# A change to a kernel

A Trainium2 kernel in raw Bass. Each change is traced through the code before it is run; then its result is given, and at the end why.

## The inputs

From the reference program:

~~~python
kernel_name = 'mk_cond_resid_d4_seqx_r4_20ee24'
~~~

The reference program's inputs, by name, type and shape:

~~~text
x: float32 [4, 512, 512]
cond_2048: float32 [4, 512]
L0_cond_W_emb: float32 [512, 1024]
L0_cond_b_emb: float32 [1024]
L0_cond_g_norm: float32 [512]
L0_cond_W_qkv: float32 [512, 1536]
L0_cond_g_q: float32 [32]
L0_cond_g_k: float32 [32]
L0_cond_W_out: float32 [512, 512]
L1_cond_W_ih: float32 [512, 1536]
L1_cond_W_hh: float32 [512, 1536]
L1_cond_b_ih: float32 [1536]
L1_cond_b_hh: float32 [1536]
L3_cond_b: float32 [512]
~~~

## The kernel

This version passes the check below. Parts that the changes do not touch are left out, as marked.

~~~python
import math
import concourse.bass as bass
from concourse import mybir
from contextlib import ExitStack
F32 = mybir.dt.float32
BF16 = mybir.dt.bfloat16
ALU = mybir.AluOpType
ACT = mybir.ActivationFunctionType
AX = mybir.AxisListType
B, T, D, HEADS = 4, 512, 512, 16
P = 128
C = D // P
NG = 4
DH = D // HEADS
TAPS = B
PAD = TAPS - 1
TP = T + PAD
TB = T // P
NI = C * B
EPS = 1e-6
NS = C * B
R_COND, R_GN, R_B3, R_BES, R_BEH, R_BN, R_GQ, R_GK, NR = 0, 4, 5, 6, 7, 8, 9, 10, 11
def build(nc, x, vec, w_emb, w_qk, w_v, w_out, w_rz, w_n, w_hh, b_rz, out):
    with ExitStack() as ctx:
        def sb(name, shape, dt=F32):
            return ctx.enter_context(nc.sbuf_tensor(name, shape, dt))
        def sem(name):
            return ctx.enter_context(nc.semaphore(name))
        ps = ctx.enter_context(nc.psum_tensor("ps", [P, 8 * 512], F32))
        bank = [ps[:, 512 * i:512 * i + 512] for i in range(8)]
        whh = sb("whh", [P, C, 3 * D])
# ... lines 32 to 34 left out
        arena = sb("arena", [P, 36608])
        def at(first, n):
            return arena[:, first:first + n]
        used = [0]
        def take(n):
            used[0] += n
            return at(used[0] - n, n)
        w_all = take(C * 3 * D)
        wqk = w_all[:, 0:8 * D].rearrange("p (c s k n) -> p c s k n", c=C, s=2, k=C)
        wv = w_all[:, 8 * D:12 * D].rearrange("p (k n) -> p k n", k=C)
# ... lines 45 to 55 left out
        NPT = 3
# ... lines 57 to 78 left out
        PQ, PK, SS, OB = 4, 5, 6, 7
# ... lines 80 to 101 left out
        SLOT, RING, HALF = 384, 16, 8
        ring = at(19456, RING * SLOT).rearrange("p (s n) -> p s n", s=RING)
        gi_d = nc.dram_tensor("gi_d", (T // 32, B, 32, 2 * NG, P), F32).ap()
# ... lines 105 to 109 left out
        UNIT = (("n", 0), ("n", 1), (0, 0), (0, 1), ("n", 2), (1, 0), (1, 1), ("n", 3), (2, 0), (2, 1))
        FINAL, LAST_N = (PQ, PK, 0, 1), (SS, OB, PQ, PK)
        def broadcast(v):
            return v.rearrange("(a n) -> a n", a=1).broadcast_to([P, v.shape[0]])
        def gate_of(c):
            return gi_n.rearrange("p (h b c) t -> p h c b t", h=2, c=2)[:, c // 2, c % 2]
        def load_ring(e, half, first, batches=B):
            slots = slice(HALF * half, HALF * half + HALF)
            for g in range(NG):
                e.dma_start(ring[32 * g:32 * g + batches, slots, 0:2 * P],
                            gi_d[first // 32, 0:batches, first % 32:first % 32 + HALF, 2 * g:2 * g + 2, :].rearrange("b t q n -> b t (q n)")
                            ).then_inc(s_ring[half], 16)
        seq2 = at(25600, NI * TP).rearrange("p (i t) -> p i t", i=NI)
        used[0] = 33840
        def tile(shape):
            v = take(math.prod(shape[1:]))
            if len(shape) == 2:
                return v
            if len(shape) == 3:
                return v.rearrange("p (a b) -> p a b", a=shape[1])
            return v.rearrange("p (a b c) -> p a b c", a=shape[1], b=shape[2])
        NH = NI // 2
        HS = 3 * NH
        hb = tile([P, 2, 2, HS + 1])
        trn = tile([P, 2, 2, P])
        trz = tile([P, 2, 64])
        r_d0 = tile([P, 2, 2 * NH])
        pre = tile([P, 2, 2 * NH])
        z_d0 = tile([P, 2, HS])
        prd = tile([P, 8 * NI * 2 * TAPS])
        st = {n: sem(n) for n in ("s_clear", "s_open", "s_h", "s_rn", "s_z", "s_tr", "s_sig", "s_pre",
                                  "s_tanh", "s_seed_rn", "s_seed_z", "s_x3", "s_pool", "s_rzpart", "s_ataken", "s_npart", "s_nfree",
                                  "s_nseed", "s_npair")}
        s_kept = [sem("s_kept0"), sem("s_kept1")]
        s_apair = [sem("s_apair0"), sem("s_apair1")]
        RN, RZ, FA, FN = (0, 1), (2, 3), 4, 5
        N_CLEAR = 8
        def h_of(u, h):
            return hb[:, u, h, 0:HS].rearrange("p (i s) -> p i s", s=3)[:, :, 2]
        def first_rows(e, groups):
            e.wait_ge(g_take, len(UNIT) + 2)
            for g in groups:
                e.dma_start(ring[32 * g + B - 1:32 * g + B, :, 0:2 * P],
                            stg[B - 1][0:RING, 2 * P * g:2 * P * g + 2 * P]).then_inc(s_first, 16)
        def has_v(n):
            return n < 0 or (n % 4 >= 2 and n // 4 + 1 < B)
        def has_out(n):
            return n >= 4 and n % 4 < 2
        def v_of(n, i):
            return n // 4 + 1, 2 * (n % 2) + i
        def out_of(n, i):
            return n // 4 - 1, 2 * (n % 2) + i
        def has_x(n):
            return n in (1, 5, 9)
        def x_products(b):
            return C * min(b + 1, 2) + max(b - 1, 0)
        with nc.Block() as block:
            @block.sync
            def _(e):
                for c in range(0, 2):
                    e.dma_start(seq_cb[:, c, 0, PAD:TP], x[:, c, 0, :]).then_inc(l_x0[c], 16)
                e.dma_start(vecT[:].rearrange("p c r -> p (c r)"), vec).then_inc(l_vec, 16)
                e.wait_ge(l_emb[1], 16)
                for c in range(2):
                    e.dma_start(wqk[:, c].rearrange("p s k n -> p (s k n)"), w_qk[:, c, :]).then_inc(l_qk[c], 16)
                e.dma_start(wv.rearrange("p k n -> p (k n)"), w_v).then_inc(l_v, 16)
                for c in range(2, C):
                    e.dma_start(wqk[:, c].rearrange("p s k n -> p (s k n)"), w_qk[:, c, :]).then_inc(l_qk[c], 16)
                e.dma_start(seq_cb[:, :, 1, PAD:TP], x[:, :, 1, :]).then_inc(l_x[0], 16)
                e.dma_start(wout.rearrange("p k n -> p (k n)"), w_out).then_inc(l_out, 16)
                for b in range(2, B):
                    e.dma_start(seq_cb[:, :, b, PAD:TP], x[:, :, b, :]).then_inc(l_x[b - 1], 16)
                e.dma_start(whh[:].rearrange("p k n -> p (k n)"), w_hh).then_inc(s_whh, 16)
                e.wait_ge(p_v, TB * B)
                e.dma_start(w_all[:, 8 * D:12 * D], w_n).then_inc(s_wn, 16)
                for s in range(2):
                    e.wait_ge(p_proj[s], NS)
                e.dma_start(w_all[:, 0:8 * D], w_rz).then_inc(s_wih, 16)
                for s in range(2):
                    e.wait_ge(d_n[s], NS)
                e.dma_start(bias_rz, broadcast(b_rz[0:2 * D])).then_inc(g_bias, 16)
                e.dma_start(bias_hh, broadcast(b_rz[2 * D:4 * D])).then_inc(g_bias, 16)
                for b in range(B - 1):
                    e.wait_ge(g_take, UNIT.index((b, 1)) + 1)
                    for q in range(P // 32):
                        e.dma_start(gi_d[q, b].rearrange("t j n -> t (j n)"), stg[b][32 * q:32 * q + 32]).then_inc(g_store[b], 16)
                e.wait_ge(g_clear, 1)
                for g in range(NG):
                    v = b_rz[4 * D + P * g:4 * D + P * g + P]
                    e.dma_start(ring[32 * g:32 * g + B, :, 2 * P:SLOT],
                                v.rearrange("(a s n) -> a s n", a=1, s=1).broadcast_to([B, RING, P])).then_inc(s_bhn, 16)
                for b in range(B - 1):
                    e.wait_ge(g_store[b], P // 32 * 16)
                for half in range(2):
                    load_ring(e, half, HALF * half, B - 1)
                e.wait_ge(s_bhn, NG * 16)
                e.wait_ge(s_whh, 16)
                first_rows(e, (0, 1))
            @block.gpsimd
            def _(e):
                def wait(sem_, n):
                    e.wait_ge(sem_, n)
                    e.sem_inc(s_apart, 1)
                def add_shift(b):
                    for c in range(C):
                        wait(d_xn, C * b + c + 1)
                        e.tensor_scalar(xnT[:, c], xnT[:, c], modT[:, 1, c, b:b + 1], 0.0, ALU.add, ALU.add
                                        ).then_inc(g_xn, 1)
                def add_first(n):
                    wait(a_exp, 8 * n + 4)
                    if n:
                        wait(p_sum, n)
                    e.tensor_tensor(acc, pT[:, (4 * n) % NPT], pT[:, (4 * n + 1) % NPT], ALU.add).then_inc(g_acc, 1)
                def add_third(n):
                    wait(g_acc, 3 * n + 1)
                    wait(a_exp, 8 * n + 6)
                    e.tensor_tensor(acc, acc, pT[:, (4 * n + 2) % NPT], ALU.add).then_inc(g_acc, 1)
                def add_last(n):
                    wait(g_acc, 3 * n + 2)
                    wait(a_exp, 8 * n + 8)
                    e.tensor_tensor(acc, acc, pT[:, (4 * n + 3) % NPT], ALU.add).then_inc(g_acc, 1)
                def add_squares(b):
                    wait(a_xsq, C * b + C)
                    e.tensor_tensor(xsq[:, 0:2], xsq[:, 0:2], xsq[:, 2:4], ALU.add).then_inc(g_xsq, 1)
                    wait(g_xsq, 2 * b - 3)
                    e.tensor_tensor(xsq[:, 0], xsq[:, 0], xsq[:, 1], ALU.add).then_inc(g_xsq, 1)
                e.memset(ident[:], 0.0).then_inc(g_const, 1)
                wait(g_const, 1)
                e.affine_select(out=ident[:], in_=ident[:], compare_op=ALU.not_equal, fill=1.0, base=0,
                                pattern=[[-1, P]], channel_multiplier=1).then_inc(g_const, 1)
                e.memset(seq[:, :, 0:PAD], 0.0).then_inc(g_const, 1)
                for n in range(NS):
                    add_first(n)
                    if has_x(n):
                        add_shift(n // 4 + 1)
                    add_third(n)
                    if n and has_x(n + 1):
                        add_squares((n + 1) // 4 + 1)
                    if n + 1 < NS:
                        add_last(n)
            @block.scalar
            def _(e):
                def squares_x(b):
                    if b:
                        e.wait_ge(l_x[b - 1], 16)
                        e.wait_ge(p_xs, x_products(b - 1))
                    for c in range(C):
                        if b == 0:
                            e.wait_ge(l_x0[c], 16)
                        e.activation(xsq[:, c], seq_cb[:, c, b, PAD:TP], ACT.Square).then_inc(a_xsq, 1)
                def rms_x(b):
                    e.wait_ge(p_xs, x_products(b))
                    if b:
                        e.wait_ge(d_xn, C * b)
                    e.activation(rxb, bank[SS], ACT.Ln, bias=eps[:], scale=1.0 / D).then_inc(a_rx, 1)
                    e.wait_ge(a_rx, 2 * b + 1)
                    e.activation(rxb, rxb, ACT.Exp, scale=-0.5).then_inc(a_rx, 1)
                def keep(s, n):
                    e.wait_ge(p_proj[s], n + 1)
                    if n:
                        e.wait_ge(d_n[s], n)
                    e.activation(raw[:, s], bank[PQ + s], ACT.Copy).then_inc(a_raw[s], 1)
                    if n:
                        e.wait_ge(p_norm[s], n)
                    e.activation(sqb[:, s], bank[PQ + s], ACT.Square).then_inc(a_sq[s], 1)
                def rms(s, n):
                    e.wait_ge(p_norm[s], n + 1)
                    e.activation(rnb[:, s], bank[SS], ACT.Ln, bias=eps[:], scale=1.0 / DH).then_inc(a_ln[s], 1)
                    e.wait_ge(a_ln[s], n + 1)
                    e.activation(rnb[:, s], rnb[:, s], ACT.Exp, scale=-0.5).then_inc(a_rn[s], 1)
                def values(n, i):
                    b, t = v_of(n, i)
                    e.wait_ge(p_v, TB * b + t + 1)
                    if b >= 2:
                        e.wait_ge(p_pv, 4 * C * (b - 1))
                    e.activation(v_nat[:, b % 2, t], bank[PQ + i], ACT.Copy).then_inc(a_v, 1)
                def tops(n):
                    e.wait_ge(p_top, n + 1)
                    e.activation(mT[:], bank[SS], ACT.Copy).then_inc(a_top, 1)
                def exponentials(n, j):
                    i = 4 * n + j
                    if i >= NPT:
                        e.wait_ge(p_pv, i - NPT + 1)
                        m, k = divmod(i - NPT, 4)
                        e.wait_ge(g_acc, 3 * m + max(k, 1))
                    for h in range(2):
                        e.wait_ge(p_st, 2 * i + h + 1)
                        e.activation(pT[:, i % NPT, 2 * h:2 * h + 2].rearrange("p g t -> p (g t)"),
                                     ps[:, 1024 * h:1024 * h + 1024], ACT.Exp).then_inc(a_exp, 1)
                def invert(n):
                    e.wait_ge(p_sum, n + 1)
                    if n:
                        e.wait_ge(d_o, n)
                    e.activation(rsum, bank[SS], ACT.Ln).then_inc(a_lsum, 1)
                    e.wait_ge(a_lsum, n + 1)
                    e.activation(rsum, rsum, ACT.Exp, scale=-1.0).then_inc(a_rsum, 1)
# ... lines 306 to 366 left out
                def scale_x(b):
                    e.wait_ge(a_rx, 2 * b + 2)
                    if b:
                        for s in range(2):
                            e.wait_ge(p_proj[s], C * b)
                        e.wait_ge(p_v, TB * b)
                    for c in range(C):
                        e.scalar_tensor_tensor(xnT[:, c], seq_cb[:, c, b, PAD:TP], modT[:, 0, c, b:b + 1], rxb,
                                               ALU.mult, ALU.mult).then_inc(d_xn, 1)
                def norm(s, n):
                    g = (gqs[:], vecT[:, 0, R_GK:R_GK + 1])[s]
                    e.wait_ge(a_rn[s], n + 1)
                    if n >= 3:
                        e.wait_ge(p_st, 8 * (n - 3) + 8)
                    e.scalar_tensor_tensor((qT, kT)[s][:, n % 3], raw[:, s], g, rnb[:, s], ALU.mult, ALU.mult
                                           ).then_inc(d_n[s], 1)
                def maxima(n, j):
                    e.wait_ge(p_s, 4 * n + j + 1)
                    for h in range(2):
                        e.tensor_reduce(top[:, n % 2, NG * j + 2 * h:NG * j + 2 * h + 2],
                                        ps[:, 1024 * h:1024 * h + 1024].rearrange("p (g n) -> p g n", g=2),
                                        AX.X, ALU.max).then_inc(d_max, 1)
                def split(n):
                    m = top[:, n % 2].rearrange("p (t g) -> p t g", t=TB)
                    th = top_h[:].rearrange("p t (g i) -> p t g i", g=NG)
                    e.wait_ge(d_max, 8 * n + 8)
                    if n:
                        e.wait_ge(p_top, n)
                    e.tensor_scalar(th[:, :, :, 0], m, -1.0, None, ALU.mult).then_inc(d_hi, 1)
                    e.wait_ge(d_hi, n + 1)
                    e.scalar_tensor_tensor(th[:, :, :, 1], m, -1.0, th[:, :, :, 0], ALU.mult, ALU.subtract
                                           ).then_inc(d_top, 1)
                def heads_out(n):
                    b, c = divmod(n, C)
                    e.wait_ge(a_rsum, n + 1)
                    if b >= 2:
                        e.wait_ge(p_out, C * (b - 1))
                    e.tensor_tensor(oT[:, b % 2, c], bank[OB], rsum, ALU.mult).then_inc(d_o, 1)
                def add_out(n, i):
                    b, c = out_of(n, i)
                    e.wait_ge(p_out, C * b + c + 1)
                    e.tensor_tensor(seq_cb[:, c, b, PAD:TP], seq_cb[:, c, b, PAD:TP], bank[PQ + i], ALU.add
                                    ).then_inc(d_out, 1)
                def take(u):
                    e.wait_ge(g_unit, u + 1)
                    b, q = UNIT[u]
                    if b == "n":
                        e.tensor_copy(n_early[:, q].rearrange("p b t -> p (b t)"), bank[PQ + u % 2][:, 0:3 * P]
                                      ).then_inc(g_take, 1)
                    else:
                        if b == 2 and q == 0:
                            e.wait_ge(g_store[0], P // 32 * 16)
                        part = slice(D * q, D * q + D)
                        e.tensor_tensor(stg[b][:, part], bank[PQ + u % 2], bias_rz[:, part], ALU.add).then_inc(g_take, 1)
                def sum_biases():
                    e.wait_ge(g_bias, 32)
                    e.tensor_tensor(bias_rz, bias_rz, bias_hh, ALU.add).then_inc(g_sum, 1)
                    e.wait_ge(g_sum, 1)
# ... lines 425 to 525 left out
            def _(e):
                def product(dst, w, v, start, stop):
                    for g in range(NG):
                        rows = slice(32 * g, 32 * g + 32)
                        last = e.matmul(dst[rows], w[:, rows], v, start=start, stop=stop)
                    return last
                def sums_x(b):
                    if b == 0:
                        e.wait_ge(d_const, 4)
                    else:
                        e.wait_ge(a_top, 4 * (b - 1) + 2)
                    if b < 2:
                        for k in range(C):
                            e.wait_ge(a_xsq, C * b + k + 1)
                            product(bank[SS], ones[:], xsq[:, k], k == 0, k == C - 1).then_inc(p_xs, 1)
                    else:
                        e.wait_ge(g_xsq, 2 * b - 2)
                        product(bank[SS], ones[:], xsq[:, 0], True, True).then_inc(p_xs, 1)
# ... lines 544 to 560 left out
                def free(e, m, i, n):
                    if i == 1 and m in (-1, 0):
                        e.wait_ge(a_v, 2 if m else TB)
                    elif m >= -2 and has_v(m):
                        b, t = v_of(m, i)
                        e.wait_ge(a_v, TB * b + t + 1)
                    elif has_out(m):
                        b, c = out_of(m, i)
                        e.wait_ge(d_out, C * b + c + 1)
                    elif n >= 1:
                        e.wait_ge(a_sq[i], n)
# ... lines 572 to 614 left out
                def tile_x(n, i, chunks):
                    if has_v(n):
                        value_tile(n, i, chunks)
                    elif has_out(n):
                        out_tile(n, i, chunks)
# ... lines 620 to 651 left out
                def out_last(c, chunks):
                    for k in chunks:
                        if k == 0 and c < 2:
                            e.wait_ge(g_take, len(UNIT) - 1 + c)
                        if k == 0 and c >= 2:
                            e.wait_ge(a_exp, 8 * NS)
                        if k == C - 1:
                            e.wait_ge(d_o, NS)
                        done = product(bank[FINAL[c]], wout[:, k, P * c:P * c + P], oT[:, (B - 1) % 2, k], k == 0, k == C - 1)
                    if C - 1 in chunks:
                        done.then_inc(p_out, 1)
# ... lines 663 to 675 left out
                def turn_tops(n):
                    if n + 1 < NS:
                        e.wait_ge(a_ln[1], n + 2)
                    else:
                        e.wait_ge(a_lsum, n - 1)
                    e.wait_ge(d_top, n + 1)
                    for t in range(TB):
                        last = product(bank[SS][:, P * t:P * t + P], top_h[:, t], ident_h[:], True, True)
                    last.then_inc(p_top, 1)
# ... lines 685 to 713 left out
                def sums(n):
                    e.wait_ge(a_top, min(n + 2, NS))
                    if has_x(n + 1):
                        e.wait_ge(a_rx, 2 * ((n + 1) // 4 + 1) + 1)
                    e.wait_ge(g_acc, 3 * n + (3 if n + 1 < NS else 2))
                    terms = [acc] if n + 1 < NS else [acc, pT[:, (4 * n + 3) % NPT]]
                    for i, src in enumerate(terms):
                        for g in range(NG):
                            last = e.matmul(bank[SS][32 * g:32 * g + 32], ones[:, 0:32], src[:, g], start=i == 0,
                                            stop=i + 1 == len(terms))
                    last.then_inc(p_sum, 1)
                def weigh_late(n, j):
                    if j >= 2:
                        weigh(n, j - 2)
                    elif n:
                        weigh(n - 1, j + 2)
                        if j:
                            sums(n - 1)
# ... lines 732 to 734 left out
                for k in range(C):
                    e.wait_ge(l_emb[k], 16)
                    for G in range(NG):
                        last = e.matmul(bank[PQ][32 * G:32 * G + B, 0:256], vecT[:, k, 0:B], wemb[:, k, :, G, :],
                                        start=k == 0, stop=k == C - 1)
                last.then_inc(p_emb, 1)
                e.wait_ge(d_turn, 1)
                project(0, 0, range(C))
# ... lines 743 to 816 left out
        AW, NW = 114, 55
        CW = 2 * NW
        RZ_AT = [min(AW * j, 2 * D - AW) for j in range(-(-2 * D // AW))]
        N_AT = [min(a, T - NW) for a in range(P, T, NW)]
        RZ_BLOCKS = [(g, first) for g in range(P // 32, T // 32) for first in RZ_AT]
        N_BLOCKS = [(first, c, b) for first in N_AT for c in range(C) for b in (0, 2)]
        BODIES = 2 * len(N_BLOCKS)
        NRZ = len(RZ_BLOCKS)
# ... lines 825 to 831 left out
        NB, POOL_OPS, END_OPS = 8, 8, 15
# ... lines 833 to 835 left out
        def conv_part(i, held=prd):
            return held[:, wide * i:wide * i + wide].rearrange("p (i s) -> p i s", s=NB)
        def along(v):
            return v.rearrange("p (i s) -> p i s", s=1).broadcast_to([P, NI, NB])
        def conv_product(e, src, k, t, held=prd):
            return e.tensor_tensor(conv_part(k, held), along(tap[:, k]), src[:, :, bass.ds(t + k, NB)], ALU.mult)
        def conv_add(e, dst, a, b, held=prd):
            return e.tensor_tensor(conv_part(dst, held), conv_part(a, held), conv_part(b, held), ALU.add)
        stores = [(P * i, P, 4 * j, 4) for i in range(TB - 1) for j in range(4)]
        stores += [(T - P, 64, 0, NI), (T - 64, 32, 0, NI), (T - 32, 32, 0, NI)]
        def store(e, first, n, item, items):
            if first + n < T:
                e.wait_ge(st["s_pool"], POOL_OPS * ((first + n) // NB) + 2)
            else:
                e.wait_ge(s_end, END_OPS)
                e.wait_ge(st["s_pool"], POOL_OPS * (T // NB - 1) + 2)
            e.dma_start(out[:, item:item + items, first:first + n], seq[:, item:item + items, first:first + n]).then_inc(s_store, 16)
        with nc.Block() as block:
            @block.sync
            def _(e):
# ... lines 856 to 867 left out
                def bring_n(r):
                    first, c, b = N_BLOCKS[r // 2]
                    e.dma_start(n_fixed, wn[:, 2 * (r % 2):2 * (r % 2) + 2, P * c:P * c + P]).then_inc(st["s_npair"], 16)
                    for i in range(2):
                        e.dma_start(n_moving[:, i].rearrange("p (b t) -> p b t", b=2),
                                    seq_cb[:, 2 * (r % 2) + i, b:b + 2, PAD + first:PAD + first + NW]).then_inc(st["s_npair"], 16)
                def keep(q):
                    e.wait_ge(st["s_ataken"], q + 2)
                    g, first = RZ_BLOCKS[q]
                    skip = RZ_AT[-2] + AW - first if first == RZ_AT[-1] else 0
                    rows = gi_d[g].rearrange("b t j n -> (b t) (j n)")
                    e.dma_start(rows[:, first + skip:first + AW], blk[:, q % 2, skip:AW]).then_inc(s_kept[q % 2], 16)
                def next_half(first):
                    if first % 32 == 0 and first >= P:
                        done = len(RZ_AT) * (first // 32 - P // 32 + 1)
                        for i in range(2):
                            e.wait_ge(s_kept[i], 16 * (1 + (done + 1 - i) // 2))
                    e.wait_ge(st["s_seed_z"], 2 * (first - HALF))
                    load_ring(e, first // HALF % 2, first)
                for i in range(2):
# ... lines 888 to 895 left out
                for q in range(T // 4):
# ... lines 897 to 899 left out
                    if q < BODIES:
                        if q + 1 < BODIES:
                            for v in range(2):
                                e.wait_ge(st["s_rzpart"], 2 * q + v + 1)
                                bring_rz(q + 1, v)
                            e.wait_ge(st["s_npart"], q + 1)
                            bring_n(q + 1)
                        if q < NRZ:
                            keep(q)
                    if step > P and step % P in (16, 20, 24, 28):
                        store(e, *stores[4 * (step // P - 1) + (step % P - 16) // 4])
                e.wait_ge(st["s_seed_z"], 2 * T)
                e.sem_inc(s_ring[0], 16 * NG)
                for s in stores[4 * (TB - 1):]:
                    store(e, *s)
                e.wait_ge(s_store, 16 * len(stores))
            @block.vector
            def _(e):
                def step(t, u):
                    def count(v):
                        return v if isinstance(v, int) else e.snap(v)
                    half = (count(2 * t + 1), count(2 * t + 2))
                    h4 = count(2 * t + 4)
                    n_at = (count(6 * t + 2), count(6 * t + 5))
                    now = count(t + PAD)
                    def turn_rn(h):
                        e.wait_ge(st["s_rn"], half[h])
                        for q in range(2):
                            e.transpose(trn[:, h, q].rearrange("p (i c s) -> p c i s", c=2, s=2)[:, :, :, 0],
                                        bank[RN[h]][:, 64 * q:64 * q + 64].rearrange("p (c i) -> p c i", c=2)
                                        ).then_inc(st["s_tr"], 1)
                    def turn_z(h):
                        e.wait_ge(st["s_z"], half[h])
                        e.transpose(trz[:, h].rearrange("p (i c) -> p c i", c=2),
                                    bank[RZ[h]][:, 0:64].rearrange("p (c i) -> p c i", c=2)
                                    ).then_inc(st["s_tr"], 1)
                    def scan_n(h):
                        e.wait_ge(st["s_tr"], n_at[h])
                        e.wait_ge(st["s_sig"], half[h])
                        e.tensor_tensor_scan(pre[:, h], r_d0[:, h], trn[:, h, 1, 0:2 * NH], 0.0,
                                             ALU.mult, ALU.add).then_inc(st["s_pre"], 1)
                    def scan_h(h):
                        e.wait_ge(st["s_tanh"], half[h])
                        e.tensor_tensor_scan(hb[:, 1 - u, h, 0:HS], z_d0[:, h], hb[:, u, h, 1:HS + 1], 0.0,
                                             ALU.mult, ALU.add).then_inc(st["s_h"], 1)
                    turn_rn(0)
                    turn_z(0)
                    scan_n(0)
                    turn_rn(1)
                    scan_h(0)
                    turn_z(1)
                    scan_n(1)
                    scan_h(1)
                    e.wait_ge(st["s_h"], h4)
                    x_now = seq[:, :, bass.ds(now, 1)].rearrange("p (h c b) t -> p h c (b t)", h=2, c=2)
                    e.tensor_tensor(x_now, x_now,
                                    hb[:, 1 - u, :, 0:HS].rearrange("p h (b c s) -> p h c b s", c=2, s=3)[:, :, :, :, 2],
                                    ALU.add).then_inc(st["s_x3"], 1)
                def take_rz(q):
                    e.wait_ge(st["s_rzpart"], 2 * q + 2)
                    if q >= NRZ:
                        e.sem_inc(st["s_ataken"], 1)
                        return
                    first = RZ_BLOCKS[q][1]
                    e.wait_ge(s_kept[q % 2], 16 * (1 + q // 2))
                    e.tensor_tensor(blk[:, q % 2], bank[FA][:, 0:AW], bias_rz[:, first:first + AW], ALU.add
                                    ).then_inc(st["s_ataken"], 1)
                def seed_n(r):
                    if r:
                        e.wait_ge(st["s_nfree"], r)
                    c = N_BLOCKS[r][1]
                    e.tensor_copy(bank[FN][:, 0:CW], vecT[:, c, R_BN:R_BN + 1].broadcast_to([P, CW])).then_inc(st["s_nseed"], 2)
                def take_n(r):
                    first, c, b = N_BLOCKS[r]
                    e.wait_ge(st["s_npart"], 2 * r + 2)
                    e.tensor_copy(gate_of(c)[:, b:b + 2, first:first + NW], bank[FN][:, 0:CW].rearrange("p (b t) -> p b t", b=2)
                                  ).then_inc(st["s_nfree"], 1)
                e.wait_ge(st["s_clear"], N_CLEAR)
                e.sem_inc(st["s_h"], 2)
                e.sem_inc(st["s_ataken"], 1)
# ... lines 980 to 991 left out
                t, done = T - NB, s_end
                e.wait_ge(st["s_pool"], POOL_OPS * (T // NB - 2) + 5)
                e.wait_ge(st["s_x3"], T)
                for src in (seq, seq2):
                    n = 0 if src is seq else 7
                    for k in range(TAPS):
                        conv_product(e, src, k, t, ended).then_inc(done, 1)
                    e.wait_ge(done, n + 2)
                    conv_add(e, 4, 0, 1, ended).then_inc(done, 1)
# ... lines 1001 to 1004 left out
                        e.tensor_tensor(seq2[:, :, t + PAD:T + PAD], conv_part(4, ended), conv_part(5, ended), ALU.add).then_inc(done, 1)
                        e.wait_ge(done, n + 7)
                    else:
                        conv_add(e, 4, 4, 5, ended).then_inc(done, 1)
                        e.wait_ge(done, n + 7)
                        e.tensor_tensor(seq[:, :, t:T], conv_part(4, ended), along(b3x[:]), ALU.add).then_inc(done, 1)
            @block.scalar
            def _(e):
                e.wait_ge(st["s_clear"], N_CLEAR)
                n_in = trn[:, :, 1, 0:2 * NH].rearrange("p h (i s) -> p h i s", s=2)[:, :, :, 1]
                def bring(t):
                    e.activation(n_in, gi_n[:, :, bass.ds(t, 1)].rearrange("p (h i) a -> p h (i a)", h=2), ACT.Copy)
                def seed_rn(h, s):
                    e.activation(bank[RN[h]][:, 0:P].rearrange("p (q n) -> p q n", q=2),
                                 at(19456 + SLOT * s + 64 * h, 512).rearrange("p (q w) -> p q w", q=2)[:, :, 0:64], ACT.Copy).then_inc(st["s_seed_rn"], 1)
                def seed_z(h, s):
                    e.activation(bank[RZ[h]][:, 0:64], ring[:, s, P + 64 * h:P + 64 * h + 64], ACT.Copy
                                 ).then_inc(st["s_seed_z"], 1)
                e.wait_ge(s_ring[0], 16 * NG)
                e.wait_ge(s_first, 16 * NG)
                for h in range(2):
                    seed_rn(h, 0)
                for h in range(2):
                    seed_z(h, 0)
                bring(0)
                with e.Fori(0, T // RING) as it:
                    for v in range(RING):
                        u = v % 2
                        t = it * RING + v
                        s = (v + 1) % RING
                        half = (e.snap(2 * t + 1), e.snap(2 * t + 2))
                        turned = [e.snap(6 * t + i) for i in range(1, 7)]
                        following = e.snap(t + 1)
                        def reset(h):
                            e.wait_ge(st["s_tr"], turned[3 * h])
                            e.activation(r_d0[:, h].rearrange("p (i s) -> p i s", s=2)[:, :, 1],
                                         trn[:, h, 0, 0:2 * NH].rearrange("p (i s) -> p i s", s=2)[:, :, 0],
                                         ACT.Sigmoid).then_inc(st["s_sig"], 1)
                        def update(h):
                            e.wait_ge(st["s_tr"], turned[3 * h + 2])
                            e.activation(z_d0[:, h].rearrange("p (i s) -> p i s", s=3)[:, :, 2], trz[:, h, 0:NH],
                                         ACT.Sigmoid)
                        def new(h):
                            e.wait_ge(st["s_pre"], half[h])
                            e.activation(hb[:, u, h, 1:HS + 1].rearrange("p (i s) -> p i s", s=3)[:, :, 0:3:2],
                                         pre[:, h].rearrange("p (i s) -> p i s", s=2)[:, :, 1:2].broadcast_to([P, NH, 2]),
                                         ACT.Tanh).then_inc(st["s_tanh"], 1)
                        if s % HALF == 0:
                            e.wait_ge(s_ring[s // HALF], (it + (1 if s else 2)) * (16 * NG))
                        reset(0)
                        e.wait_ge(st["s_tr"], turned[1])
                        seed_rn(0, s)
                        update(0)
                        new(0)
                        reset(1)
                        e.wait_ge(st["s_tr"], turned[4])
                        seed_rn(1, s)
                        update(1)
                        new(1)
                        seed_z(0, s)
                        seed_z(1, s)
                        bring(following)
            @block.tensor
            def _(e):
                wv = whh[:].rearrange("p c (q G n) -> p c q G n", q=3, G=NG)
                rn, z = slice(0, 3, 2), slice(1, 2)
                def products(u, dst, gates, h, k2):
                    n = len(range(3)[gates]) * 64
                    for k in (2 * k2, 2 * k2 + 1):
                        hv = h_of(u, k // 2).rearrange("p (b c) -> p b c", c=2)[:, :, k % 2]
                        for G in range(NG):
                            last = e.matmul(bank[dst[h]][32 * G:32 * G + B, 0:n], hv, wv[:, k, gates, G, 64 * h:64 * h + 64],
                                            start=False, stop=k2 == 1 and k == C - 1, skip_group_check=True)
                    return last
                def count(v):
                    return v if isinstance(v, int) else e.snap(v)
                def begin(t, u):
                    half = (count(2 * t + 1), count(2 * t + 2))
                    e.wait_ge(st["s_h"], half[0])
                    e.wait_ge(st["s_seed_rn"], half[0])
                    products(u, RN, rn, 0, 0)
                    e.wait_ge(st["s_seed_rn"], half[1])
                    products(u, RN, rn, 1, 0)
                def end(t, u):
                    half = (count(2 * t + 1), count(2 * t + 2))
                    e.wait_ge(st["s_h"], half[1])
                    products(u, RN, rn, 0, 1).then_inc(st["s_rn"], 1)
                    e.wait_ge(st["s_seed_z"], half[0])
                    products(u, RZ, z, 0, 0)
                    products(u, RZ, z, 0, 1).then_inc(st["s_z"], 1)
                    products(u, RN, rn, 1, 1).then_inc(st["s_rn"], 1)
                    e.wait_ge(st["s_seed_z"], half[1])
                    products(u, RZ, z, 1, 0)
                    products(u, RZ, z, 1, 1).then_inc(st["s_z"], 1)
                def chunk_rz(k, columns):
                    for g in range(NG):
                        rows = slice(32 * g, 32 * g + 32)
                        last = e.matmul(bank[FA][rows, columns], a_fixed[:, k, rows], a_moving[:, k, columns],
                                        start=k == 0, stop=k == C - 1, skip_group_check=True)
                    return last
                def chunk_n(k, columns):
                    for g in range(NG):
                        rows = slice(32 * g, 32 * g + 32)
                        last = e.matmul(bank[FN][rows, columns], n_fixed[:, k, rows], n_moving[:, k, columns],
                                        start=False, stop=k == 1, skip_group_check=True)
                    return last
                def part(v, q):
                    every, first, second = slice(0, AW), slice(0, AW // 2), slice(AW // 2, AW)
                    if v == 0:
                        e.wait_ge(st["s_ataken"], e.snap(q + 1))
                        e.wait_ge(s_apair[0], e.snap(q * 32 + 32))
                        chunk_rz(0, every)
                        chunk_rz(1, first)
                    elif v == 1:
                        chunk_rz(1, second).then_inc(st["s_rzpart"], 1)
                        e.wait_ge(s_apair[1], e.snap(q * 32 + 32))
                        chunk_rz(2, every)
                    elif v == 2:
                        chunk_rz(3, every).then_inc(st["s_rzpart"], 1)
                        e.wait_ge(st["s_nseed"], e.snap(q + 1))
                        e.wait_ge(st["s_npair"], e.snap(q * 48 + 48))
                        chunk_n(0, slice(0, NW))
                    else:
                        chunk_n(0, slice(NW, CW))
                        chunk_n(1, slice(0, CW)).then_inc(st["s_npart"], 1)
                e.wait_ge(st["s_clear"], N_CLEAR)
                begin(0, 0)
                with e.Fori(0, BODIES) as it:
# ... lines 1133 to 1141 left out
            def _(e):
                e.wait_ge(st["s_clear"], N_CLEAR)
                s = st["s_pool"]
                def wait(sem_, n):
                    e.wait_ge(sem_, n)
                    e.sem_inc(s_apart, 1)
                def batch(it, t, finish):
                    def let_in(m):
                        wait(st["s_x3"], it * NB + NB + m)
                    def made(n):
                        wait(s, it * POOL_OPS + n)
                    let_in(0)
                    if finish:
                        made(0)
                        conv_add(e, 6, 6, 7)
                    conv_product(e, seq, 0, t).then_inc(s, 1)
                    let_in(1)
                    if finish:
                        made(1)
                        e.tensor_tensor(seq[:, :, bass.ds(t - NB, NB)], conv_part(6), conv_part(3), ALU.add)
                    conv_product(e, seq, 1, t).then_inc(s, 1)
                    let_in(2)
                    made(2)
                    conv_product(e, seq, 2, t)
                    conv_product(e, seq, 3, t).then_inc(s, 1)
                    let_in(3)
                    made(3)
                    conv_add(e, 4, 0, 1)
                    conv_add(e, 5, 2, 3).then_inc(s, 1)
                    let_in(4)
                    made(4)
                    e.tensor_tensor(seq2[:, :, bass.ds(t + PAD, NB)], conv_part(4), conv_part(5), ALU.add).then_inc(s, 1)
                    let_in(5)
                    made(5)
                    conv_product(e, seq2, 0, t)
                    conv_product(e, seq2, 1, t).then_inc(s, 1)
                    let_in(6)
                    made(6)
                    conv_product(e, seq2, 2, t)
                    e.tensor_tensor(conv_part(6), conv_part(0), along(b3x[:]), ALU.add).then_inc(s, 1)
                    let_in(7)
                    made(7)
                    conv_product(e, seq2, 3, t)
                    conv_add(e, 7, 1, 2).then_inc(s, 1)
                batch(0, 0, False)
                with e.Fori(1, T // NB - 1) as it:
                    batch(it, e.snap(it * NB), True)
                n = POOL_OPS * (T // NB - 1)
                wait(st["s_x3"], T)
                wait(s, n)
                conv_add(e, 6, 6, 7).then_inc(s, 1)
                wait(s, n + 1)
                e.tensor_tensor(seq[:, :, T - 2 * NB:T - NB], conv_part(6), conv_part(3), ALU.add).then_inc(s, 1)
                wait(s, n + 2)
_INS = ['x', 'cond_2048', 'L0_cond_W_emb', 'L0_cond_b_emb', 'L0_cond_g_norm', 'L0_cond_W_qkv', 'L0_cond_g_q',
        'L0_cond_g_k', 'L0_cond_W_out', 'L1_cond_W_ih', 'L1_cond_W_hh', 'L1_cond_b_ih', 'L1_cond_b_hh', 'L3_cond_b']
def kernel(**inputs):
# ... lines 1199 to 1202 left out
    def rows(w):
        return w.reshape(C, P, -1).transpose(1, 0, 2)
    def by_group(w):
        return w.reshape(-1, w.shape[-1] // D, C, NG, DH).transpose(0, 1, 3, 2, 4).reshape(w.shape)
    def rz_blocks(w):
        return by_group(w).reshape(-1, 2, NG, P).transpose(0, 2, 1, 3).reshape(w.shape)
    def by_feature(v):
        return v.reshape(C, P).T
    def by_head(g):
        return np.broadcast_to(np.tile(g, NG)[:, None], (P, C))
# ... lines 1213 to 1231 left out
    for name, a in laid.items():
        a = np.ascontiguousarray(a)
        arrays[f"in_{name}"] = a
        args.append(nc.dram_tensor(f"in_{name}", a.shape, mybir.dt.from_np(a.dtype), kind="ExternalInput").ap())
    args.append(nc.dram_tensor("out_0", (P, NI, T), F32, kind="ExternalOutput").ap())
# ... lines 1237 to 1240 left out
~~~

## The check

Each version is built for the chip and then run in the instruction-level simulator with its race detector on. The run must end, and the outputs must be finite and agree with the reference within bounds. A version can fail by a data race, a semaphore race, a deadlock, NaN or inf, wrong values, a read of memory that it has not written, or a refusal by the build. The simulator fills memory that was never written with NaN and refuses most reads of bytes that still belong to an earlier tile.

## Change 1, to the kernel above

~~~diff
--- before.py
+++ after.py
@@ -137,12 +137,15 @@
         pre = tile([P, 2, 2 * NH])
         z_d0 = tile([P, 2, HS])
         prd = tile([P, 8 * NI * 2 * TAPS])
-        st = {n: sem(n) for n in ("s_clear", "s_open", "s_h", "s_rn", "s_z", "s_tr", "s_sig", "s_pre",
-                                  "s_tanh", "s_seed_rn", "s_seed_z", "s_x3", "s_pool", "s_rzpart", "s_ataken", "s_npart", "s_nfree",
-                                  "s_nseed", "s_npair")}
+        st = {n: sem(n) for n in ("s_clear", "s_h", "s_r", "s_z", "s_n", "s_tr", "s_tz", "s_tn", "s_sig", "s_zs", "s_pre",
+                                  "s_tanh", "s_seed_r", "s_seed_z", "s_seed_n", "s_x3", "s_pool", "s_rzpart", "s_ataken",
+                                  "s_npart", "s_nfree", "s_nseed", "s_npair")}
         s_kept = [sem("s_kept0"), sem("s_kept1")]
         s_apair = [sem("s_apair0"), sem("s_apair1")]
-        RN, RZ, FA, FN = (0, 1), (2, 3), 4, 5
+        FA, FN = 4, 5
+        gate_r = (bank[0][:, 0:64], bank[1][:, 0:64])
+        gate_n = (bank[0][:, 64:128], bank[2][:, 0:64])
+        gate_z = (bank[1][:, 64:128], bank[3][:, 0:64])
         N_CLEAR = 8
         def h_of(u, h):
             return hb[:, u, h, 0:HS].rearrange("p (i s) -> p i s", s=3)[:, :, 2]
@@ -920,35 +923,37 @@
                         return v if isinstance(v, int) else e.snap(v)
                     half = (count(2 * t + 1), count(2 * t + 2))
                     h4 = count(2 * t + 4)
-                    n_at = (count(6 * t + 2), count(6 * t + 5))
                     now = count(t + PAD)
-                    def turn_rn(h):
-                        e.wait_ge(st["s_rn"], half[h])
-                        for q in range(2):
-                            e.transpose(trn[:, h, q].rearrange("p (i c s) -> p c i s", c=2, s=2)[:, :, :, 0],
-                                        bank[RN[h]][:, 64 * q:64 * q + 64].rearrange("p (c i) -> p c i", c=2)
-                                        ).then_inc(st["s_tr"], 1)
+                    def turn(dst, src):
+                        return e.transpose(dst, src.rearrange("p (c i) -> p c i", c=2))
+                    def turn_r(h):
+                        e.wait_ge(st["s_r"], half[h])
+                        turn(trn[:, h, 0].rearrange("p (i c s) -> p c i s", c=2, s=2)[:, :, :, 0], gate_r[h]).then_inc(st["s_tr"], 1)
+                    def turn_n(h):
+                        e.wait_ge(st["s_n"], half[h])
+                        turn(trn[:, h, 1].rearrange("p (i c s) -> p c i s", c=2, s=2)[:, :, :, 0], gate_n[h]).then_inc(st["s_tn"], 1)
                     def turn_z(h):
                         e.wait_ge(st["s_z"], half[h])
-                        e.transpose(trz[:, h].rearrange("p (i c) -> p c i", c=2),
-                                    bank[RZ[h]][:, 0:64].rearrange("p (c i) -> p c i", c=2)
-                                    ).then_inc(st["s_tr"], 1)
+                        turn(trz[:, h].rearrange("p (i c) -> p c i", c=2), gate_z[h]).then_inc(st["s_tz"], 1)
                     def scan_n(h):
-                        e.wait_ge(st["s_tr"], n_at[h])
                         e.wait_ge(st["s_sig"], half[h])
+                        e.wait_ge(st["s_tn"], half[h])
                         e.tensor_tensor_scan(pre[:, h], r_d0[:, h], trn[:, h, 1, 0:2 * NH], 0.0,
                                              ALU.mult, ALU.add).then_inc(st["s_pre"], 1)
                     def scan_h(h):
+                        e.wait_ge(st["s_zs"], half[h])
                         e.wait_ge(st["s_tanh"], half[h])
                         e.tensor_tensor_scan(hb[:, 1 - u, h, 0:HS], z_d0[:, h], hb[:, u, h, 1:HS + 1], 0.0,
                                              ALU.mult, ALU.add).then_inc(st["s_h"], 1)
-                    turn_rn(0)
+                    turn_r(0)
+                    turn_n(0)
+                    turn_r(1)
+                    scan_n(0)
                     turn_z(0)
-                    scan_n(0)
-                    turn_rn(1)
+                    turn_n(1)
                     scan_h(0)
+                    scan_n(1)
                     turn_z(1)
-                    scan_n(1)
                     scan_h(1)
                     e.wait_ge(st["s_h"], h4)
                     x_now = seq[:, :, bass.ds(now, 1)].rearrange("p (h c b) t -> p h c (b t)", h=2, c=2)
@@ -1014,17 +1019,20 @@
                 n_in = trn[:, :, 1, 0:2 * NH].rearrange("p h (i s) -> p h i s", s=2)[:, :, :, 1]
                 def bring(t):
                     e.activation(n_in, gi_n[:, :, bass.ds(t, 1)].rearrange("p (h i) a -> p h (i a)", h=2), ACT.Copy)
-                def seed_rn(h, s):
-                    e.activation(bank[RN[h]][:, 0:P].rearrange("p (q n) -> p q n", q=2),
-                                 at(19456 + SLOT * s + 64 * h, 512).rearrange("p (q w) -> p q w", q=2)[:, :, 0:64], ACT.Copy).then_inc(st["s_seed_rn"], 1)
+                def seed(gate, part, h, s):
+                    first = P * part + 64 * h
+                    return e.activation(gate[h], ring[:, s, first:first + 64], ACT.Copy)
+                def seed_r(h, s):
+                    seed(gate_r, 0, h, s).then_inc(st["s_seed_r"], 1)
                 def seed_z(h, s):
-                    e.activation(bank[RZ[h]][:, 0:64], ring[:, s, P + 64 * h:P + 64 * h + 64], ACT.Copy
-                                 ).then_inc(st["s_seed_z"], 1)
+                    seed(gate_z, 1, h, s).then_inc(st["s_seed_z"], 1)
+                def seed_n(h, s):
+                    seed(gate_n, 2, h, s).then_inc(st["s_seed_n"], 1)
                 e.wait_ge(s_ring[0], 16 * NG)
                 e.wait_ge(s_first, 16 * NG)
                 for h in range(2):
-                    seed_rn(h, 0)
-                for h in range(2):
+                    seed_r(h, 0)
+                    seed_n(h, 0)
                     seed_z(h, 0)
                 bring(0)
                 with e.Fori(0, T // RING) as it:
@@ -1033,17 +1041,16 @@
                         t = it * RING + v
                         s = (v + 1) % RING
                         half = (e.snap(2 * t + 1), e.snap(2 * t + 2))
-                        turned = [e.snap(6 * t + i) for i in range(1, 7)]
                         following = e.snap(t + 1)
                         def reset(h):
-                            e.wait_ge(st["s_tr"], turned[3 * h])
+                            e.wait_ge(st["s_tr"], half[h])
                             e.activation(r_d0[:, h].rearrange("p (i s) -> p i s", s=2)[:, :, 1],
                                          trn[:, h, 0, 0:2 * NH].rearrange("p (i s) -> p i s", s=2)[:, :, 0],
                                          ACT.Sigmoid).then_inc(st["s_sig"], 1)
                         def update(h):
-                            e.wait_ge(st["s_tr"], turned[3 * h + 2])
+                            e.wait_ge(st["s_tz"], half[h])
                             e.activation(z_d0[:, h].rearrange("p (i s) -> p i s", s=3)[:, :, 2], trz[:, h, 0:NH],
-                                         ACT.Sigmoid)
+                                         ACT.Sigmoid).then_inc(st["s_zs"], 1)
                         def new(h):
                             e.wait_ge(st["s_pre"], half[h])
                             e.activation(hb[:, u, h, 1:HS + 1].rearrange("p (i s) -> p i s", s=3)[:, :, 0:3:2],
@@ -1052,50 +1059,62 @@
                         if s % HALF == 0:
                             e.wait_ge(s_ring[s // HALF], (it + (1 if s else 2)) * (16 * NG))
                         reset(0)
-                        e.wait_ge(st["s_tr"], turned[1])
-                        seed_rn(0, s)
+                        seed_r(0, s)
+                        e.wait_ge(st["s_tn"], half[0])
+                        seed_n(0, s)
+                        reset(1)
+                        new(0)
                         update(0)
-                        new(0)
-                        reset(1)
-                        e.wait_ge(st["s_tr"], turned[4])
-                        seed_rn(1, s)
+                        seed_z(0, s)
+                        seed_r(1, s)
+                        new(1)
                         update(1)
-                        new(1)
-                        seed_z(0, s)
+                        bring(following)
+                        e.wait_ge(st["s_tn"], half[1])
+                        seed_n(1, s)
                         seed_z(1, s)
-                        bring(following)
             @block.tensor
             def _(e):
                 wv = whh[:].rearrange("p c (q G n) -> p c q G n", q=3, G=NG)
-                rn, z = slice(0, 3, 2), slice(1, 2)
-                def products(u, dst, gates, h, k2):
-                    n = len(range(3)[gates]) * 64
+                def weights(k, G, parts):
+                    if parts == "r0 n0":
+                        return wv[:, k, 0:3:2, G, 0:64]
+                    if parts == "r1 z0":
+                        first = P * G + 64
+                        return whh[:, k, first:first + 2 * (D - 64)].rearrange("p (q n) -> p q n", q=2)[:, :, 0:64]
+                    gate, h = "rzn".index(parts[0]), int(parts[1])
+                    return wv[:, k, gate, G, 64 * h:64 * h + 64]
+                def products(u, dst, parts, k2, stop):
                     for k in (2 * k2, 2 * k2 + 1):
                         hv = h_of(u, k // 2).rearrange("p (b c) -> p b c", c=2)[:, :, k % 2]
                         for G in range(NG):
-                            last = e.matmul(bank[dst[h]][32 * G:32 * G + B, 0:n], hv, wv[:, k, gates, G, 64 * h:64 * h + 64],
-                                            start=False, stop=k2 == 1 and k == C - 1, skip_group_check=True)
+                            last = e.matmul(dst[32 * G:32 * G + B], hv, weights(k, G, parts),
+                                            start=False, stop=stop and k % 2 == 1, skip_group_check=True)
                     return last
                 def count(v):
                     return v if isinstance(v, int) else e.snap(v)
                 def begin(t, u):
                     half = (count(2 * t + 1), count(2 * t + 2))
                     e.wait_ge(st["s_h"], half[0])
-                    e.wait_ge(st["s_seed_rn"], half[0])
-                    products(u, RN, rn, 0, 0)
-                    e.wait_ge(st["s_seed_rn"], half[1])
-                    products(u, RN, rn, 1, 0)
+                    e.wait_ge(st["s_seed_r"], half[0])
+                    e.wait_ge(st["s_seed_n"], half[0])
+                    products(u, bank[0][:, 0:128], "r0 n0", 0, False)
+                    e.wait_ge(st["s_seed_r"], half[1])
+                    e.wait_ge(st["s_seed_z"], half[0])
+                    products(u, bank[1][:, 0:128], "r1 z0", 0, False)
                 def end(t, u):
                     half = (count(2 * t + 1), count(2 * t + 2))
                     e.wait_ge(st["s_h"], half[1])
-                    products(u, RN, rn, 0, 1).then_inc(st["s_rn"], 1)
-                    e.wait_ge(st["s_seed_z"], half[0])
-                    products(u, RZ, z, 0, 0)
-                    products(u, RZ, z, 0, 1).then_inc(st["s_z"], 1)
-                    products(u, RN, rn, 1, 1).then_inc(st["s_rn"], 1)
+                    products(u, gate_r[0], "r0", 1, True).then_inc(st["s_r"], 1)
+                    products(u, gate_n[0], "n0", 1, True).then_inc(st["s_n"], 1)
+                    products(u, gate_r[1], "r1", 1, True).then_inc(st["s_r"], 1)
+                    products(u, gate_z[0], "z0", 1, True).then_inc(st["s_z"], 1)
+                    e.wait_ge(st["s_seed_n"], half[1])
+                    products(u, gate_n[1], "n1", 0, False)
+                    products(u, gate_n[1], "n1", 1, True).then_inc(st["s_n"], 1)
                     e.wait_ge(st["s_seed_z"], half[1])
-                    products(u, RZ, z, 1, 0)
-                    products(u, RZ, z, 1, 1).then_inc(st["s_z"], 1)
+                    products(u, gate_z[1], "z1", 0, False)
+                    products(u, gate_z[1], "z1", 1, True).then_inc(st["s_z"], 1)
                 def chunk_rz(k, columns):
                     for g in range(NG):
                         rows = slice(32 * g, 32 * g + 32)
~~~

### Trace

1. Hunks in order.
- Hunk 1: `s_rn` and `s_seed_rn` go; `s_r`, `s_n`, `s_tz`, `s_tn`, `s_zs`, `s_seed_r`, `s_seed_n` come; `s_open` is dropped. New PSUM map: bank 0 holds r0 (columns 0:64) and n0 (64:128), bank 1 holds r1 (0:64) and z0 (64:128), bank 2 holds n1, bank 3 holds z1.
- Hunk 2 (vector `step`): one transpose per gate, each with its own semaphore; `scan_h` gains a wait on `s_zs`; new order r0, n0, r1, scan_n0, z0, n1, scan_h0, scan_n1, z1, scan_h1.
- Hunk 3 (scalar seeds): `seed(gate, part, h, s)` reads `ring[:, s, 128*part + 64*h : +64]`.
- Hunk 4 (scalar loop): waits become `half[h]`; `update` increments `s_zs`; seeds and `bring` are reordered.
- Hunk 5 (tensor): `weights`, a new `products`, `begin` and `end` split by gate.

2. Is `s_open` still named somewhere? No printed line uses it. Lines 425-525, 856-867, 888-895, 897-899, 980-991 and 1133-1141 are left out, and with them whatever increments `s_clear` up to `N_CLEAR = 8`; the verdict does not rest on them. The net number of semaphores grows by four, against the 256 on the core, of which some are reserved.

3. Shapes and indices. `"r1 z0"`: `first = 128*G + 64`, length 896; for G=3 the slice is 448:1344, inside 1536. With q=2, n=448, q=0 gives r columns 128G+64 onward (r, half 1), and q=1 starts at 128G+512, which is z, half 0. This matches bank 1's layout r1 then z0. `"r0 n0"` takes gates 0 and 2, columns 0:64, 128 output columns. `"rzn".index` gives r=0, z=1, n=2, as in the old slices. Seeds: part 0 reads 64h, part 1 reads 128+64h, part 2 reads 256+64h, at most 384 = SLOT; the old `seed_rn` read offsets 64h and 256+64h, so the data agree.

4. Counts. Each new semaphore is raised twice per step, half 0 before half 1. Step t waits for 2t+1 and 2t+2: t=0 waits 1, 2; t=255 waits 511, 512; t=511 waits 1023, 1024. The prologue seeds raise each seed semaphore to 2, step t raises it to 2t+4. `s_seed_z` therefore ends at 1026, which meets `wait_ge(st["s_seed_z"], 2 * T)`.

5. Bank 0, tensor against vector, at t=0. In `end`:
- `products(u, gate_r[0], "r0", 1, True).then_inc(st["s_r"], 1)` writes bank 0, columns 0:64, partitions 32G..32G+3 for all four G, and raises `s_r` to 1.
- The next line, `products(u, gate_n[0], "n0", 1, True)`, has no wait before it and issues eight matmuls into bank 0, columns 64:128, on the same four quadrants.
- On the vector engine, `turn_r(0)` waits only `e.wait_ge(st["s_r"], half[h])`, value 1, and reads `gate_r[0]`, bank 0, all 128 partitions. It is the first instruction of the step, so no earlier wait in the step covers `s_n`.

Does anything keep the transpose apart from the n0 matmuls? `s_n` is first awaited in `turn_n(0)`, after the transpose. The tensor engine waits for no vector semaphore between the two `products` lines. In the old code `s_rn` rose only after both gates of the bank were complete. The Trainium skill, "PSUM — Partial Sum Buffer", states that two engines on one bank and quadrant at once collide even at disjoint columns, so guarding goes by bank and not by address. The read of r0 and the writes of n0 are unordered in one bank, at t=0 and at every later step, and the read is released exactly when those writes begin.

6. Bank 1, the same pattern. `gate_r[1]` products raise `s_r` to 2; the `gate_z[0]` products follow at once into bank 1, columns 64:128. `turn_r(1)` has waited for `s_r` 2 and, earlier, `s_n` 1, neither of which covers the z0 matmuls; `s_z` is first awaited in `turn_z(0)`. This is a second unordered pair, a few instructions after the first.

7. Scalar seeds against the other engines.
- `seed_r(0, s)` follows `reset(0)`, which waited `s_tr` 2t+1, so the bytes of r0 have been read. It writes bank 0 before `e.wait_ge(st["s_tn"], half[0])`, hence while the n0 matmuls or `turn_n(0)` may still use bank 0: another bank conflict.
- `seed_n(0, s)` stands behind the `s_tn` wait; by then both transposes of bank 0 are complete.
- `seed_z(0, s)` and `seed_r(1, s)` follow `reset(1)` (`s_tr` 2t+2) and `update(0)` (`s_tz` 2t+1), so both readers of bank 1 are done.
- `seed_n(1, s)` follows its `s_tn` wait and `seed_z(1, s)` follows `update(1)` with `s_tz` 2t+2; banks 2 and 3 each hold one gate, and the tensor engine waits for `s_seed_n` and `s_seed_z` at `half[1]` before writing them.

8. Written-bits. All products run `start=False` onto seeded data, which adds only where a matmul left the bit set. Bank 2 uses columns 0:64 as before, bank 3 likewise, banks 0 and 1 columns 0:128 as before, on the same quadrants. The footprint is unchanged, so the state the first block leaves serves the same columns.

9. `bring(following)` writes the odd slots of `trn[:, :, 1]`, read by `scan_n(0)` and `scan_n(1)`. It stands after `new(1)`, which waited `s_pre` 2t+2, so both scans of step t are done. It carries no increment. The next `scan_n(0)` waits `s_sig` 2t+3, raised by `reset(0)` of step t+1, later on the same queue; the PSUM page calls the ScalarE queue strict FIFO, which does not by itself state completion order. This link existed before the change and is no weaker now.

10. Deadlock? At t=0: `s_r` 1, `turn_r(0)`, `reset(0)`, `turn_n(0)` on `s_n` 1, `turn_r(1)`, `reset(1)`, `scan_n(0)` on `s_sig` 1 and `s_tn` 1, `new(0)`, `turn_z(0)`, `update(0)`, `turn_n(1)`, `scan_h(0)` on `s_zs` 1 and `s_tanh` 1, `scan_n(1)`, `new(1)`, `turn_z(1)`, `update(1)`, `scan_h(1)`. All of `end(0)` depends only on prologue seeds and the initial `s_h` of 2. `begin(1)` needs `s_h` 3, `s_seed_r` 3 and 4, `s_seed_n` 3, `s_seed_z` 3; `seed_r(1)` precedes `new(1)` and needs nothing from step 1. Every wait is met without a cycle.

11. Weighing. Indices, counts and progress hold. Three accesses share a bank with another engine without an ordering semaphore: `turn_r(0)` against the n0 matmuls in bank 0, `seed_r(0, s)` against those matmuls and `turn_n(0)`, and `turn_r(1)` against the z0 matmuls in bank 1. The first is met at t=0 and is unordered on every schedule. The remaining doubt is whether the detector compares banks or only bytes, since the columns are disjoint. The forecast is a PSUM bank conflict in bank 0, reported as a data race.

Verdict before the run: it fails with a data race (chance of passing: 14 in 100).

### Result

The version failed with a data race.

~~~text
PsumBankConflict: PSUM bank conflict (core 0): DVE READ(ps) and the earlier PE WRITE(ps) both use PSUM bank 0, partitions 0-31, and nothing orders them: the earlier instruction is PE instruction #2841 and engine DVE is only synchronized with PE instructions through #2836.
Prior Instruction I-21499 :  PE Matmult out=[dt.float32@ps_set+64:[[4096, 4], [1, 64]]] in=[dt.float32@whh_set+5632:[[6144, 128], [1, 64]], dt.float32@arena_set+33870:[[36608, 128], [6, 4]]] start_tensor_calc=False stop_tensor_calc=True tile_size=(128, 32) tile_position=(0, 0) 
Current Instruction I-6972 : DVE StreamTranspose wait:S[s_r]>=1 out=[dt.float32@arena_set+33940:[[36608, 128], [2, 2], [4, 32]]] in=[dt.float32@ps_set:[[4096, 128], [1, 64]]]  update:S[s_tr]++1
~~~

## Trying a fix

Step 5 found it: DVE reads bank 0 after `s_r` >= 1, PE #2836, while PE #2841 writes n0. Steps 6 and 7 name its siblings. One cure: in each shared bank, both products finished before any transpose, and both transposes before a seed; reordering uses existing semaphores.

~~~diff
--- before.py
+++ after.py
@@ -1060,6 +1060,6 @@
                             e.wait_ge(s_ring[s // HALF], (it + (1 if s else 2)) * (16 * NG))
                         reset(0)
+                        e.wait_ge(st["s_tn"], half[0])
                         seed_r(0, s)
-                        e.wait_ge(st["s_tn"], half[0])
                         seed_n(0, s)
                         reset(1)
@@ -1106,8 +1106,8 @@
                     half = (count(2 * t + 1), count(2 * t + 2))
                     e.wait_ge(st["s_h"], half[1])
+                    products(u, gate_n[0], "n0", 1, True).then_inc(st["s_n"], 1)
                     products(u, gate_r[0], "r0", 1, True).then_inc(st["s_r"], 1)
-                    products(u, gate_n[0], "n0", 1, True).then_inc(st["s_n"], 1)
+                    products(u, gate_z[0], "z0", 1, True).then_inc(st["s_z"], 1)
                     products(u, gate_r[1], "r1", 1, True).then_inc(st["s_r"], 1)
-                    products(u, gate_z[0], "z0", 1, True).then_inc(st["s_z"], 1)
                     e.wait_ge(st["s_seed_n"], half[1])
                     products(u, gate_n[1], "n1", 0, False)
~~~

With n0 before r0 and z0 before r1, each `s_r` count covers every PE write to its shared bank. `seed_r(0, s)` now follows both bank 0 transposes. All counts stay the same, and `end` still waits for nothing that its own step produces, so no cycle appears. The remaining risk is a second race among the reordered scalar and vector operations, or in left-out lines, that the early stop hid; the printed chains look closed. Chance of passing: 85 in 100.

The patched version passed the check.

The run confirms that no bank conflict remains between the transposes, seeds and products that the simulator ran; the patched version was not run on a chip. It cures the fault: the shared-bank accesses are now ordered. It gives up the overlap of `turn_r(0)` with the n0 products, of `turn_r(1)` with the z0 products, and of `seed_r(0, s)` with `turn_n(0)`. Neither hunk was tested alone.

## Why change 1 failed

The Trainium skill, "PSUM — Partial Sum Buffer", decides it: two engines must not use one bank and quadrant at once, even at disjoint columns. It reports a collision error and wrong reads on trn2, so on a chip the transpose could meet both whenever the accesses overlap in time. Before the change one product wrote both gates of bank 0, and `s_rn` rose only after it.

The trace in hindsight. The forecast was right, and step 5 decided it by naming the reported pair. The result settles step 11's doubt: the detector compares banks, not only bytes. The bank 1 pair of step 6 and the `seed_r(0, s)` conflict of step 7 were not reported, because the run stopped at the first; the patched version has neither. Step 1 puts the reordered seeds and `bring` in hunk 4; the diff reorders them in hunk 5, which changes nothing in the forecast. Steps 2, 8 and 10 rested in part on left-out lines.

To carry over. When one semaphore for several results in a PSUM bank is split into one per result, check that each access to that bank and quadrant is ordered, before or after, against every access of another engine to them, reads included, and not only against those to its own columns.
